# A change to a kernel

A Trainium2 kernel in raw Bass. Each change is traced through the code before it is run; then its result is given, and at the end why.

## The inputs

From the reference program:

~~~python
kernel_name = 'mk_perceiver_d1_seqx_r2_57d936'
~~~

The reference program's inputs, by name, type and shape:

~~~text
x: float32 [1, 512, 1024]
ctx_2048: float32 [1, 8192, 1024]
mask_BxSx4224_bf0: bool [1, 512, 2112]
L0_xattn_wq: float32 [1024, 1024]
L0_xattn_wk: float32 [1024, 1024]
L0_xattn_wv: float32 [1024, 1024]
L0_xattn_wo: float32 [1024, 1024]
L0_attn_Wq: float32 [1024, 1024]
L0_attn_bq: float32 [1024]
L0_attn_Wk: float32 [1024, 1024]
L0_attn_bk: float32 [1024]
L0_attn_Wv: float32 [1024, 1024]
L0_attn_bv: float32 [1024]
L0_ffn_ln_gamma: float32 [1024]
L0_ffn_ln_beta: float32 [1024]
L0_ffn_spline_bases: float32 [64, 16, 16]
L0_ffn_spline_slopes: float32 [64, 16, 16]
L0_ffn_output_scale: float32 [64]
~~~

## The kernel

This version passes the check below. Parts that the changes do not touch are left out, as marked.

~~~python
from contextlib import ExitStack
import concourse.bass as bass
from concourse import mybir
F32 = mybir.dt.float32
F32R = mybir.dt.float32r
ALU = mybir.AluOpType
ACT = mybir.ActivationFunctionType
X = mybir.AxisListType.X
P = 128
T = 512
D = 1024
NT = T // P
NC = D // P
KV = 8192
NB = KV // T
HALF = 512
HEADS = 16
HD = D // HEADS
TOPK = 62
TILES = 64
CLUSTERS = 8
SLICE = D // TILES
# ... lines 23 to 30 left out
WQ, WK, WV = 0, 4, 8
# ... lines 32 to 35 left out
WO = V15 + 2
SV, SQ, SK = WO + 4, WO + 8, WO + 12
T_X = 0
T_P = 8
T_O = T_P + 4 * (NB + 1)
T_Y = T_O + 8
A_Q, A_K, A_V, A_O, A_SV, A_SQ, A_SK = (8 * n for n in range(7))
# ... lines 43 to 48 stand in the diff
    def link(self, ins):
        self.n += 1
        ins.then_inc(self.sem, 1)
        self.eng.wait_ge(self.sem, self.n)
def program(nc, x_in, k_in, v_in, wq, wk, wv, wo, sv, sq, sk, bq, bk, bv, gamma, beta, bases, slopes, scale, out):
    with ExitStack() as ctx:
        def sb(name, shape, dt=F32):
            return ctx.enter_context(nc.sbuf_tensor(name, shape, dt))
        def sem(name):
            return ctx.enter_context(nc.semaphore(name))
        psum = ctx.enter_context(nc.psum_tensor("psum", [P, 8, 512], F32))
        xT = sb("xT", [P, 2, NC, T], F32R)
        qT = sb("qT", [P, 2, NC, T], F32R)
        slot = sb("slot", [P, 4, 2, 2048], F32R)
        klo = sb("klo", [P, NC, T], F32R)
        xres = sb("xres", [P, NT, D])
        oacc = sb("oacc", [P, NT, D])
# ... lines 66 to 72 stand in the diff
        top8 = sb("top8", [HEADS, 8])
        bqc = sb("bqc", [P, NC])
        bkc = sb("bkc", [P, NC])
        steps = sb("steps", [P, GRID])
        stat = sb("stat", [P, NT, 2, 6])
        mv = sb("mv", [P, NT, 2])
        var = sb("var", [P, NT])
        rs0 = sb("rs0", [P, NT])
        rsq = sb("rsq", [P, NT, 3])
# ... lines 82 to 96 left out
        tsc = sb("tsc", [P, TILES])
# ... lines 98 to 101 left out
        slo = sb("slo", [TILES, 3, SLICE])
        pT = xT[:, :, 0:4, :]
        pT_last = xT[:, :, 4:8, :]
        oT = qT
        qa = slot[:, 2:4].rearrange("p s h n -> p (s h n)").rearrange("p (h t) -> p h t", h=HEADS)
        qstack = qT[:].rearrange("p s c t -> p (s c) t")
        kstack = qa
        val = oacc
        qf = prob[:, 0:2]
# ... lines 111 to 117 stand in the diff
        local = slot[0:HEADS, 0, 0, 1536:2048]
        spread = slot[0:TILES, 1, 1, D:2 * D]
        ssign = slot[:, 0, 1, D:2 * D]
        signs = slot[:, 1, 0, 0:D]
        ones = slot[0:TILES, 1, 0, D:D + P]
        onehot = slot[:, 1, 1, 0:NT * TILES].rearrange("p (i t) -> p i t", i=NT)
        gam = raw[:, 0, 0:D]
        bet = raw[:, 0, D:2 * D]
# ... lines 126 to 135 left out
        x_full = [sem(f"x_full{t}") for t in range(NT)]
        raw_full = [sem(f"raw_full{s}") for s in range(2)]
        consts_full = sem("consts_full")
        tables_full = sem("tables_full")
        bv_full = sem("bv_full")
        affine_full = sem("affine_full")
        piece_hi, piece_lo = sem("piece_hi"), sem("piece_lo")
        half_used = sem("half_used")
        ln_var, ln_pow, ln_ready, xn_ready = sem("ln_var"), sem("ln_pow"), sem("ln_ready"), sem("xn_ready")
        t_full, t_hi, t_lo = sem("t_full"), sem("t_hi"), sem("t_lo")
        proj_ready, proj_hi, proj_out = sem("proj_ready"), sem("proj_hi"), sem("proj_out")
        s_ready, row_max, bias_ready = sem("s_ready"), sem("row_max"), sem("bias_ready")
        prev_kept, p_ready, alpha_ready = sem("prev_kept"), sem("p_ready"), sem("alpha_ready")
        alpha_taken, l_scaled, l_done = sem("alpha_taken"), sem("l_scaled"), sem("l_done")
        pv_ready, o_done = sem("pv_ready"), sem("o_done")
        state_zero = sem("state_zero")
        consts_ready = sem("consts_ready")
        pool_step = sem("pool_step")
# ... lines 154 to 159 stand in the diff
        ht_full, ht_out, ho_ready, ho_taken = sem("ht_full"), sem("ht_out"), sem("ho_ready"), sem("ho_taken")
        spread_ready, ssign_full, ssign_ready = sem("spread_ready"), sem("ssign_full"), sem("ssign_ready")
        xln_ready, base_ready = sem("xln_ready"), sem("base_ready")
        xff_ready, gamma_done = sem("xff_ready"), sem("gamma_done")
        xf_ready, sign_ready = sem("xf_ready"), sem("sign_ready")
        mm_ready, mm_full, mm_taken = sem("mm_ready"), sem("mm_full"), sem("mm_taken")
        wide_ready = sem("wide_ready")
        gath_ready, rows_picked, picked = sem("gath_ready"), sem("rows_picked"), sem("picked")
        tile_done, stored = [sem(f"tile_done{i}") for i in range(NT)], sem("stored")
# ... lines 169 to 175 left out
        def vrows(s0, kt, h, dh):
            at = (kt % 2) * D + dh * HALF
            return slot[:, s0 + kt // 2, h, at:at + HALF]
        def consumed(eng, m):
            kind, i = divmod(m, 4)
            if kind in (0, 1, 5, 6):
                eng.wait_ge(proj_ready, 8 * kind + 2 * (i + 1))
            elif i % 2:
                eng.wait_ge(proj_ready, 8 * kind + 2 * (i + 1))
            else:
                eng.wait_ge(half_used, 2 * (kind - 2) + i // 2 + 1)
        @block.sync
        def _(sp):
            def piece(par, src):
                sp.dma_start(raw[:, par, :], src).then_inc(raw_full[par], 16)
            def weight(n, w, i):
                if n >= 2:
                    sp.wait_ge(piece_lo, n - 1)
                piece(n % 2, w[i])
            for t in range(NT):
                sp.dma_start(xres[:, t, :], x_in[t * P:(t + 1) * P, :]).then_inc(x_full[t], 16)
# ... lines 197 to 199 left out
            sp.dma_start(bkc[:], bk).then_inc(consts_full, 16)
# ... lines 201 to 209 left out
            def keys(n_lo, b):
                for i in range(2):
                    sp.wait_ge(piece_lo, n_lo + i)
                    piece(i, k_in[b, i] if isinstance(b, int) else k_in[bass.ds(b, 1), i].rearrange("b p n -> (b p) n"))
            def values(n_lo, b):
                for i in range(2):
                    sp.wait_ge(piece_lo, n_lo + i)
# ... lines 217 to 235 left out
            sp.wait_ge(piece_lo, SK + 4)
            sp.dma_start(gam, gamma.partition_broadcast(P)).then_inc(affine_full, 16)
            sp.dma_start(bet, beta.partition_broadcast(P)).then_inc(affine_full, 16)
            for i in (0, 1, 2, 3):
                sp.wait_ge(tile_done[i], 1)
                sp.dma_start(out[i * P:(i + 1) * P, :], xres[:, i, :]).then_inc(stored, 16)
            sp.wait_ge(stored, 16 * NT)
        @block.gpsimd
        def _(pool):
            chain = Tally(pool, pool_step)
            chain.link(nc.gpsimd.memset(ident[:], 0.0))
            nc.gpsimd.affine_select(out=ident[:], in_=ident[:], compare_op=ALU.not_equal, fill=1.0, base=0,
                                    pattern=[[-1, P]], channel_multiplier=1).then_inc(consts_ready, 1)
            nc.gpsimd.memset(power[:], -0.5).then_inc(consts_ready, 1)
            def rsqrt(k, n):
# ... lines 251 to 277 stand in the diff
            nc.gpsimd.memset(o32[:, 0:320], FAR)
            nc.gpsimd.memset(o32[:, 320:576], 0.0)
            nc.gpsimd.memset(o32[:, 576:896], FAR).then_inc(outside_ready, 1)
            pool.wait_ge(outside_ready, 1)
            def flags(u):
                i, h = divmod(u, HEADS)
# ... lines 284 to 287 left out
                nc.gpsimd.tensor_scalar(flag[0:HEADS, u % FLAGS, :], local[:, i * P:(i + 1) * P].bitcast(F32),
                                        ident[0:HEADS, h:h + 1], 1.0, ALU.mult, ALU.mult).then_inc(flag_ready, 1)
                pool.wait_ge(flag_ready, u + 1)
            def affine(i):
# ... lines 292 to 294 left out
                nc.gpsimd.tensor_tensor(xff, xff, gam, ALU.mult).then_inc(gamma_done, 1)
                pool.wait_ge(gamma_done, i + 1)
                nc.gpsimd.tensor_tensor(xff, xff, bet, ALU.add).then_inc(xf_ready, 1)
                pool.wait_ge(xf_ready, i + 1)
            def base(i):
                pool.wait_ge(xln_ready, i + 1)
                nc.gpsimd.tensor_tensor(xres[:, i, :], xres[:, i, :], xln, ALU.add).then_inc(base_ready, 1)
# ... lines 302 to 320 left out
            for i in range(2):
                pool.wait_ge(wide_ready, i + 1)
                nc.gpsimd.tensor_tensor(xres[:, i, :], xres[:, i, :], wide[i], ALU.add).then_inc(tile_done[i], 1)
                pool.wait_ge(tile_done[i], 1)
        @block.scalar
        def _(act):
            def split(par, full, dst):
                act.wait_ge(raw_full[par], full)
                nc.scalar.copy(dst, raw[:, par, :]).then_inc(piece_hi, 1)
            def weight(n, s, used=None):
                if used is not None:
                    consumed(act, used - 1)
                split(n % 2, 16 * (n // 2 + 1), slot[:, s, 0, :])
            def natural(e, dst, t, hf, bank0=4, ring=2):
                act.wait_ge(t_full, e + 1)
                nc.scalar.copy(dst[:, 0, 4 * hf:4 * hf + 4, t * P:(t + 1) * P],
                               psum[:, bank0 + e % ring, :].rearrange("p (c t) -> p c t", c=4)).then_inc(t_hi, 1)
            def normalise(k, t):
                act.wait_ge(ln_ready, k + 1)
                nc.scalar.activation(oacc[:, t, :], xres[:, t, :], ACT.Identity, bias=rsq[:, t, 0:1],
                                     scale=rsq[:, t, 2:3]).then_inc(xn_ready, 1)
            for t in range(NT + 1):
                if t < NT:
                    normalise(t, t)
# ... lines 345 to 352 stand in the diff
                nc.scalar.copy(dst, psum[:, bank_of(a), :]).then_inc(proj_hi, 1)
            for j in range(4):
                for m in range(2):
                    hi_of(A_Q + 2 * j + m, qT[:, 0, 2 * j + m, :])
                n = WQ + j + 2
# ... lines 358 to 375 left out
            def v_self(eh, t):
                act.wait_ge(proj_ready, A_V + 4 * eh + t + 1)
                nc.scalar.copy(vrows(2, t, 0, eh), psum[:, 4 * (1 - eh) + t, :]).then_inc(proj_hi, 1)
            def turn(e, kt, dst=pT):
                act.wait_ge(t_full, e + 1)
                nc.scalar.copy(dst[:, 0, kt, :], psum[:, 4 + kt % 2, :]).then_inc(t_hi, 1)
# ... lines 382 to 437 left out
            def q_hi(j):
                act.wait_ge(f_ready, j + 1)
                nc.scalar.copy(qstack[0:HD, 2 * j, :], qf[0:HD, j % 2, :])
                nc.scalar.copy(qstack[HD:P, 2 * j + 1, :], qf[HD:P, j % 2, :]).then_inc(fh_ready, 1)
            def k_hi(j):
                act.wait_ge(f_ready, NC + j + 1)
                nc.scalar.copy(kstack[0:HD, 2 * j, :], qf[0:HD, j % 2, :])
                nc.scalar.copy(kstack[HD:P, 2 * j + 1, :], qf[HD:P, j % 2, :]).then_inc(fh_ready, 1)
                nc.scalar.copy(kstack[HD:P, 2 * j, :], qf[0:HD, j % 2, :])
                nc.scalar.copy(kstack[0:HD, 2 * j + 1, :], qf[HD:P, j % 2, :]).then_inc(f_lo, 1)
            for i in range(4):
                weight(SQ + i, (2 + i) % 4, 16 + i + 1)
            for j in range(NC):
# ... lines 451 to 467 stand in the diff
                    act.wait_ge(ho_taken, 2 * (u // HEADS - 1))
                nc.scalar.activation(hprob[u % 3][:], psum[:, u % 3, :], ACT.Exp, bias=hbias[:, u % 4:u % 4 + 1],
                                     scale=S_SCALE, accum_out=hsum[:, (u // HEADS) % 2, u % HEADS:u % HEADS + 1]
                                     ).then_inc(hp_ready, 1)
            def head_turn(u):
# ... lines 473 to 475 left out
                nc.scalar.copy(hpT[:, u % 2, :], psum[:, 3, :]).then_inc(ht_out, 1)
            def sign(i):
                act.wait_ge(xf_ready, i + 1)
                nc.scalar.activation(signs, xff, ACT.Sign).then_inc(sign_ready, 1)
# ... lines 480 to 485 stand in the diff
                    head_exp(u)
                if u == 9:
                    act.wait_ge(ssign_full, 1)
                    nc.scalar.copy(ssign, psum[:, 6:8, :].rearrange("p a t -> p (a t)")).then_inc(ssign_ready, 1)
            sign(NT - 1)
        @block.vector
        def _(dve):
            chain = Tally(dve, dve_step)
            V = nc.vector
            def split_lo(n, par, dst, hi):
                dve.wait_ge(piece_hi, n + 1)
                V.tensor_tensor(dst, raw[:, par, :], hi.bitcast(F32), ALU.subtract).then_inc(piece_lo, 1)
            def weight(n, s):
                split_lo(n, n % 2, slot[:, s, 1, :], slot[:, s, 0, :])
# ... lines 500 to 502 left out
            def variance(n):
                dve.wait_ge(dve_step, chain.n)
                chain.link(V.bn_aggr(mv[:, n, :], stat[:, n].rearrange("p g s -> p (g s)")))
                V.tensor_scalar(var[:, n:n + 1], mv[:, n, 1:2], EPS, None, ALU.add).then_inc(ln_var, 1)
            def stats(src, n):
                for g in range(2):
                    half_stats(src, n, g)
                variance(n)
            def root(k, n):
                dve.wait_ge(ln_pow, k + 1)
                a, b, c = (rsq[:, n, m:m + 1] for m in range(3))
                chain.link(V.scalar_tensor_tensor(out=a, in0=rs0[:, n:n + 1], scalar=var[:, n:n + 1],
# ... lines 515 to 528 stand in the diff
                at = (4 * hf, 4 * hf + 4)
                V.tensor_tensor(dst[:, 1, at[0]:at[1], t * P:(t + 1) * P],
                                psum[:, bank0 + e % ring, :].rearrange("p (c t) -> p c t", c=4),
                                dst[:, 0, at[0]:at[1], t * P:(t + 1) * P].bitcast(F32),
                                ALU.subtract).then_inc(t_lo, 1)
            V.memset(nbias[:], BIG)
            V.memset(lsum[:], 0.0)
            for g in range(GRID):
# ... lines 537 to 554 stand in the diff
                V.tensor_tensor(dst, psum[:, bank_of(a), :], hi.bitcast(F32), ALU.subtract).then_inc(proj_out, 1)
            for j in range(4):
                for m in range(2):
                    lo_of(A_Q + 2 * j + m, qT[:, 1, 2 * j + m, :], qT[:, 0, 2 * j + m, :])
                weight(WQ + j + 2, j % 2)
            dve.wait_ge(t_full, T_X + 8)
# ... lines 561 to 565 left out
            def row_bias(u, q, j, first=False):
                dve.wait_ge(s_ready, u + 1)
                V.tensor_reduce(rmax[:, q:q + 1], psum[:, q, :], X, ALU.max).then_inc(row_max, 1)
# ... lines 569 to 575 left out
            def row_sums(j):
                dve.wait_ge(alpha_ready, 4 * (j + 1))
                V.tensor_tensor(lsum[:], lsum[:], alpha[:], ALU.mult).then_inc(l_scaled, 1)
                dve.wait_ge(l_scaled, j + 1)
                V.tensor_tensor(lsum[:], lsum[:], rsum[:], ALU.add).then_inc(l_done, 1)
            def v_self(eh, t):
                dve.wait_ge(proj_hi, A_V + 4 * eh + t + 1)
                V.tensor_tensor(vrows(2, t, 1, eh), psum[:, 4 * (1 - eh) + t, :], vrows(2, t, 0, eh).bitcast(F32),
                                ALU.subtract).then_inc(proj_out, 1)
            def out_add(j, g):
                dh, q = divmod(g, NT)
                dve.wait_ge(pv_ready, 8 * j + g + 1)
                o = oacc[:, q, dh * HALF:(dh + 1) * HALF]
                V.scalar_tensor_tensor(out=o, in0=o, scalar=alpha_o[:, q:q + 1], in1=psum[:, 6 + g % 2, :],
                                       op0=ALU.mult, op1=ALU.add).then_inc(o_done, 1)
            def turn_lo(e, kt, dst=pT):
                dve.wait_ge(t_hi, e + 1)
                V.tensor_tensor(dst[:, 1, kt, :], psum[:, 4 + kt % 2, :], dst[:, 0, kt, :].bitcast(F32),
                                ALU.subtract).then_inc(t_lo, 1)
# ... lines 595 to 673 left out
            def residual(eh, t):
                dve.wait_ge(proj_ready, A_O + 4 * eh + t + 1)
                r = xres[:, t, eh * HALF:(eh + 1) * HALF]
                V.scalar_tensor_tensor(out=r, in0=psum[:, 4 * eh + t, :], scalar=linv[:, t:t + 1], in1=r,
                                       op0=ALU.mult, op1=ALU.add).then_inc(proj_out, 1)
            for t in range(NT):
                residual(0, t)
            dve.wait_ge(proj_out, A_O + NT)
            for t in range(NT):
                half_stats(xres[:, t, :], t, 0)
            for i in range(2):
                weight(SV + i, (2 + i) % 4)
            dve.wait_ge(t_full, T_Y)
            for t in range(NT + 2):
                if t < NT:
                    residual(1, t)
# ... lines 690 to 697 stand in the diff
            for i in range(2, 4):
                weight(SV + i, (2 + i) % 4)
            dve.wait_ge(tables_full, 48)
            chain.link(V.tensor_reduce(slo[:, 0, :], tables[:, 1, :].rearrange("p (j g) -> p j g", j=SLICE), X,
                                       ALU.add))
            V.tensor_scalar(slo[:, 1, :], slo[:, 0, :], 0.0, None, ALU.is_gt)
            chain.link(V.tensor_scalar(slo[:, 2, :], slo[:, 0, :], 0.0, None, ALU.is_lt))
            chain.link(V.tensor_tensor(slo[:, 1, :], slo[:, 1, :], slo[:, 2, :], ALU.subtract))
            dve.wait_ge(bv_full, 16)
            def values(eh, t):
                dve.wait_ge(proj_ready, A_SV + 4 * eh + t + 1)
                V.tensor_tensor(val[:, t, eh * HALF:(eh + 1) * HALF], psum[:, 4 * (1 - eh) + t, :],
                                bvb[:, eh * HALF:(eh + 1) * HALF], ALU.add).then_inc(proj_out, 1)
# ... lines 711 to 716 left out
            dve.wait_ge(proj_out, A_SQ)
            weight(SQ + 3, 1)
            def biased(j, a, bias):
                dve.wait_ge(proj_ready, a + 1)
                if j >= 2:
                    dve.wait_ge(f_lo_of[j - 2][0], f_lo_of[j - 2][1])
                    if j - 2 < NC:
                        dve.wait_ge(sq_ready, j - 1)
                V.tensor_scalar(qf[:, j % 2, :], psum[:, 6 + j % 2, :], bias, None,
                                ALU.add).then_inc(f_ready, 1)
                dve.wait_ge(f_ready, j + 1)
            f_lo_of = [(fh_ready, j + 1) for j in range(NC)] + [(f_lo, j + 1) for j in range(NC)]
            def q_lo(j):
                biased(j, A_SQ + j, bqc[:, j:j + 1])
                dve.wait_ge(fh_ready, j + 1)
                V.tensor_tensor(qstack[HD:P, 2 * j, :], qf[0:HD, j % 2, :], qstack[0:HD, 2 * j, :].bitcast(F32),
# ... lines 733 to 740 stand in the diff
                V.tensor_tensor(klo[HD:P, j, :], qf[HD:P, j % 2, :], kstack[HD:P, 2 * j + 1, :].bitcast(F32),
                                ALU.subtract).then_inc(proj_out, 1)
            dve.wait_ge(consts_full, 32)
            for j in range(NC):
                q_lo(j)
                if j in (5, 7):
                    weight(SK + (j - 5) // 2, (j - 5) // 2)
            def top_round(r):
                chain.link(V.max(out=top8[:], in_=norms))
# ... lines 750 to 774 stand in the diff
                if u >= 4:
                    dve.wait_ge(hp_ready, u - 3)
                V.tensor_scalar(hbias[:, u % 4:u % 4 + 1], hmax[:, u % 2:u % 2 + 1], -S_SCALE, None,
                                ALU.mult).then_inc(hbias_ready, 1)
            def heads_out(i, hf):
                dve.wait_ge(ho_ready, HEADS * i + 8 * hf + 8)
                chain.link(V.reciprocal(hinv[:], hsum[:, i % 2, 8 * hf:8 * hf + 8]))
# ... lines 782 to 788 left out
                V.tensor_tensor(r, r, tmp, ALU.add).then_inc(ho_taken, 1)
                dve.wait_ge(ho_taken, 2 * i + hf + 1)
            def route(i, step):
# ... lines 792 to 801 left out
                elif step == 2:
                    normalise(xres[:, i, :], xln, k, n, xln_ready)
                elif step == 3:
                    dve.wait_ge(xln_ready, i + 1)
                    stats(xln, n + 1)
                elif step == 4:
# ... lines 808 to 814 stand in the diff
                                           op1=ALU.add).then_inc(xf_ready, 1)
                elif step == 6:
                    dve.wait_ge(sign_ready, i + 1)
                    if i == 0:
                        dve.wait_ge(ssign_ready, 1)
                    chain.link(V.tensor_tensor(signs, signs.bitcast(F32), ssign.bitcast(F32), ALU.mult))
# ... lines 821 to 845 left out
                elif step == 12:
# ... lines 847 to 853 left out
                    V.scalar_tensor_tensor(out=mmx[:, 1, :], in0=oh32, scalar=small[:, 3:4], in1=tsc[:],
                                           op0=ALU.mult, op1=ALU.subtract).then_inc(mm_ready, 1)
            def extremes(i):
                dve.wait_ge(mm_full, i + 1)
                bank = psum[0:TILES, turn_bank(i), :]
                V.tensor_reduce(tmm[:, 0, i:i + 1], bank[:, P:2 * P], X, ALU.min)
                V.tensor_reduce(tmm[:, 1, i:i + 1], bank[:, 2 * P:3 * P], X, ALU.max)
                V.tensor_copy(ohT[:, i, :], bank[:, 0:P]).then_inc(mm_taken, 1)
            beside = {4: (1,), 5: (2,), 6: (3,), 7: (4,), 13: (6,), 14: (7,), 15: (8,)}
# ... lines 863 to 869 stand in the diff
                    dve.wait_ge(ho_taken, 2 * i + 1)
                    route(i, 0)
                if i >= 1:
                    if h == 3:
                        heads_out(i - 1, 1)
                    for step in beside.get(h, ()):
# ... lines 876 to 928 left out
            for i in range(NT):
                t3 = [P, TILES, SLICE]
                V.tensor_tensor(wide[i].rearrange("p (t j) -> p t j", t=TILES),
                                onehot[:, i, :].bitcast(F32).unsqueeze(2).to_broadcast(t3),
                                u[:, i, :].unsqueeze(1).to_broadcast(t3), ALU.mult).then_inc(wide_ready, 1)
                if i >= 2:
                    dve.wait_ge(wide_ready, i + 1)
                    V.tensor_tensor(xres[:, i, :], xres[:, i, :], wide[i], ALU.add).then_inc(tile_done[i], 1)
        @block.tensor
        def _(pe):
            def mm3(dst, st, mov, first, last):
                for n, (a, c) in enumerate(((0, 0), (0, 1), (1, 0))):
                    ins = nc.tensor.matmul(dst, st(a), mov(c), start=first and n == 0, stop=last and n == 2)
                return ins
            def natural(e, src, t, hf, bank0=4, ring=2):
                if ring == 2:
                    pe.wait_ge(t_lo, e - 1)
                for c in range(4):
                    at = (4 * hf + c) * P
                    ins = nc.tensor.transpose(psum[:, bank0 + e % ring, c * P:(c + 1) * P], src[:, t, at:at + P],
                                              ident[:])
                ins.then_inc(t_full, 1)
            pe.wait_ge(consts_ready, 1)
            for t in range(NT):
# ... lines 953 to 965 stand in the diff
                    if side:
                        side(a)
            def rows(n, s, dh, bank0, src, ready):
                pe.wait_ge(piece_lo, n + 1)
                w = wrows(s)
# ... lines 971 to 976 stand in the diff
                        ins.then_inc(proj_ready, 1)
                if dh == 0:
                    ins.then_inc(half_used, 1)
            pe.wait_ge(t_lo, 8)
            for j in range(4):
                columns(WQ + j, j % 2, A_Q + 2 * j, lambda a: pe.wait_ge(proj_out, a - 1) if a >= 2 else None)
            for j in range(4):
                columns(WK + j, j % 2, A_K + 2 * j, lambda a: pe.wait_ge(proj_out, a - 1))
            def scores(u, q, s0):
                for c in range(NC):
                    ins = mm3(psum[:, q, :], lambda h: qT[:, h, c, q * P:(q + 1) * P], lambda h: kchunk(s0, c, h),
                              c == 0, c == NC - 1)
                ins.then_inc(s_ready, 1)
            def own_values(t, eh, dh):
                if eh == 0 and dh == 0 and t == 2:
                    pe.wait_ge(proj_out, A_V)
# ... lines 993 to 996 left out
            def turn(e, kt):
                pe.wait_ge(t_lo, e - 1)
                for q in range(NT):
                    ins = nc.tensor.transpose(psum[:, 4 + kt % 2, q * P:(q + 1) * P],
                                              prob[:, q, kt * P:(kt + 1) * P], ident[:])
                ins.then_inc(t_full, 1)
            rows(WV, 0, 0, 4, xT, lambda t: own_values(t, 0, 0))
            pe.wait_ge(proj_out, A_V)
# ... lines 1005 to 1008 left out
            pe.wait_ge(proj_out, A_V + 4)
            rows(WV + 3, 1, 1, 0, xT, lambda t: own_values(t, 1, 1))
            turn(T_P + 3, 3)
            def with_values(j, g, s0, free, src=pT):
                dh, q = divmod(g, NT)
                if free is not None:
                    pe.wait_ge(o_done, free)
                for kt in range(4):
                    ins = mm3(psum[:, 6 + g % 2, :], lambda h: src[:, h, kt, q * P:(q + 1) * P],
                              lambda h: vrows(s0, kt, h, dh), kt == 0, kt == 3)
                ins.then_inc(pv_ready, 1)
# ... lines 1020 to 1022 left out
            for q in range(NT):
                pe.wait_ge(piece_lo, K0 + 2)
                pe.wait_ge(proj_out, A_V + 4 + q + 1)
# ... lines 1026 to 1028 left out
            def block_scores(b, keys_lo):
                pe.wait_ge(piece_lo, keys_lo)
# ... lines 1031 to 1039 left out
            with pe.Fori(1, NB - 1) as b:
                block_scores(b, LOOP0 + 4 * (b - 1))
                pe.wait_ge(piece_lo, LOOP0 + 4 * (b - 1) + 2)
# ... lines 1043 to 1045 left out
            pe.wait_ge(piece_lo, V14 + 2)
# ... lines 1047 to 1053 left out
            pe.wait_ge(piece_lo, V15 + 2)
# ... lines 1055 to 1059 left out
            def wo_ready(t, eh, dh):
                if eh == 0 and dh == 0:
                    if t == 0:
                        pe.wait_ge(t_lo, T_O + 4)
                    if t >= 1:
                        q = t - 1
                        pe.wait_ge(o_done, 8 * NB + 4 + q + 1)
                        natural(T_O + 4 + q, oacc, q, 1)
                if eh == 0 and dh == 1 and t == 0:
                    pe.wait_ge(o_done, 8 * NB + 8)
                    natural(T_O + 7, oacc, 3, 1)
                if eh == 0 and dh == 1:
                    pe.wait_ge(t_lo, T_O + 5 + t)
# ... lines 1073 to 1080 stand in the diff
                    pe.wait_ge(proj_out, A_O + 4)
                for hf in range(2):
                    natural(T_Y + 2 * t + hf, oacc, t, hf, 0)
            for eh in range(2):
                for dh in range(2):
                    i = 2 * eh + dh
                    rows(WO + i, (2 + i) % 4, dh, 4 * eh, oT, lambda t: wo_ready(t, eh, dh))
            def sv_ready(t, eh, dh):
                if eh == 0 and dh == 0:
# ... lines 1090 to 1092 left out
                    pe.wait_ge(proj_out, A_O + 4 + t + 1)
            for eh in range(2):
                for dh in range(2):
                    i = 2 * eh + dh
                    rows(SV + i, (2 + i) % 4, dh, 4 * (1 - eh), xT, lambda t: sv_ready(t, eh, dh))
            def norm(j):
# ... lines 1099 to 1121 stand in the diff
                at = slice(i * P, (i + 1) * P)
                if i == 0:
                    pe.wait_ge(f_lo, h // 2 + 1)
                    pe.wait_ge(proj_out, A_SK + h // 2 + 1)
                if u >= 3:
                    pe.wait_ge(hp_ready, u - 2)
                dst = psum[:, u % 3, :]
                nc.tensor.matmul(dst, qstack[:, h, at], kstack[:, h, :], start=True, stop=False)
                nc.tensor.matmul(dst, qstack[half, h, at], klo[half, h // 2, :], start=False, stop=False)
                pe.wait_ge(flag_ready, u + 1)
                if u == 0:
                    pe.wait_ge(outside_ready, 1)
# ... lines 1134 to 1139 stand in the diff
                    pe.wait_ge(ht_out, u)
                for kt in range(4):
                    ins = nc.tensor.transpose(psum[:, 3, kt * P:(kt + 1) * P], hprob[u % 3][:, kt * P:(kt + 1) * P],
                                              ident[:])
                ins.then_inc(ht_full, 1)
            def head_values(u):
                i, h = divmod(u, HEADS)
# ... lines 1147 to 1153 left out
                for kt in range(4):
                    ins = nc.tensor.matmul(psum[:, 4 + 2 * (i % 2) + h // 8, (h % 8) * HD:(h % 8 + 1) * HD],
                                           hpT[:, u % 2, kt * P:(kt + 1) * P], val[:, kt, h * HD:(h + 1) * HD],
                                           start=(kt == 0), stop=(kt == 3))
                ins.then_inc(ho_ready, 1)
            def mm_turn(i):
                pe.wait_ge(mm_ready, i + 1)
                pe.wait_ge(ho_taken, 2 * (i + 2) if i + 1 < NT else 2 * i)
                if i >= 2:
                    pe.wait_ge(mm_taken, i - 1)
                bank = psum[0:TILES, turn_bank(i), :]
                nc.tensor.transpose(bank[:, 0:P], onehot[:, i, :].bitcast(F32), ident[:])
# ... lines 1166 to 1172 stand in the diff
                if u == 6:
                    pe.wait_ge(spread_ready, 1)
                    for s in range(2):
                        ins = nc.tensor.matmul(psum[:, 6 + s, :], ones, spread[:, s * HALF:(s + 1) * HALF],
                                               start=True, stop=True)
                    ins.then_inc(ssign_full, 1)
                if 2 <= u <= NU + 1:
# ... lines 1180 to 1182 left out
            pe.wait_ge(hp_ready, NU)
# ... lines 1184 to 1196 left out
            pe.wait_ge(ht_out, NU)
# ... lines 1198 to 1202 left out
def kernel(**inputs):
# ... lines 1204 to 1208 left out
    def columns(w):
        return np.ascontiguousarray(w.reshape(8, 128, 4, 256).transpose(2, 1, 0, 3)).reshape(4, 128, 2048)
# ... lines 1211 to 1236 left out
~~~

## The check

Each version is built for the chip and then run in the instruction-level simulator with its race detector on. The run must end, and the outputs must be finite and agree with the reference within bounds. A version can fail by a data race, a semaphore race, a deadlock, NaN or inf, wrong values, a read of memory that it has not written, or a refusal by the build. The simulator fills memory that was never written with NaN and refuses most reads of bytes that still belong to an earlier tile.

## Change 1, to the kernel above

~~~diff
--- before.py
+++ after.py
@@ -43,6 +43,7 @@
 NU = NT * HEADS
 FLAGS = 8
 AHEAD = 4
+FIRST = 3
 class Tally:
     def __init__(self, eng, sem):
         self.eng, self.sem, self.n = eng, sem, 0
@@ -66,7 +67,7 @@
         raw = sb("raw", [P, 2, 2048])
         prob = sb("prob", [P, 4, T])
         ident = sb("ident", [P, P])
-        heads = sb("heads", [P, NC, HEADS])
+        halves = sb("halves", [P, 2])
         tables = sb("tables", [TILES, 2, SLICE * GRID])
         gath = sb("gath", [TILES, 4])
         spare = sb("spare", [P, T])
@@ -111,7 +112,7 @@
         sqr = prob[:, 2:4]
         bvb = prob[:].rearrange("p a t -> p (a t)")[:, 0:D]
         norms = spare[0:HEADS, :]
-        hprob = [prob[:, 0], prob[:, 1], spare]
+        hprob = [spare, prob[:, 0], prob[:, 1]]
         hpT = prob[:, 2:4]
         outside = slot[:, 0, 0, 0:896]
         flag = slot[:, 0, 1, 0:FLAGS * P].rearrange("p (r q) -> p r q", r=FLAGS)
@@ -154,6 +155,7 @@
         dve_step = sem("dve_step")
         f_ready, fh_ready, f_lo = sem("f_ready"), sem("fh_ready"), sem("f_lo")
         sq_ready, norm_part = sem("sq_ready"), sem("norm_part")
+        norms_kept, norms_turned = sem("norms_kept"), sem("norms_turned")
         local_ready, outside_ready = sem("local_ready"), sem("outside_ready")
         flag_ready = sem("flag_ready")
         hs_ready, hbias_ready, hp_ready = sem("hs_ready"), sem("hbias_ready"), sem("hp_ready")
@@ -251,27 +253,38 @@
                 pool.wait_ge(ln_var, k + 1)
                 nc.gpsimd.tensor_tensor(rs0[:, n:n + 1], var[:, n:n + 1], power[:], ALU.pow).then_inc(ln_pow, 1)
                 pool.wait_ge(ln_pow, k + 1)
+            def shift(k, n):
+                rsqrt(k, n)
+                a, b, c = (rsq[:, n, m:m + 1] for m in range(3))
+                if k >= NT:
+                    pool.wait_ge(xn_ready, NT)
+                chain.link(nc.gpsimd.tensor_scalar(a, rs0[:, n:n + 1], var[:, n:n + 1], rs0[:, n:n + 1], ALU.mult,
+                                                   ALU.mult))
+                chain.link(nc.gpsimd.tensor_scalar(b, a, -0.5, 1.5, ALU.mult, ALU.add))
+                chain.link(nc.gpsimd.tensor_tensor(c, b, rs0[:, n:n + 1], ALU.mult))
+                nc.gpsimd.tensor_scalar(a, mv[:, n, 0:1], c, -1.0, ALU.mult, ALU.mult).then_inc(ln_ready, 1)
+                pool.wait_ge(ln_ready, k + 1)
             pool.wait_ge(consts_ready, 2)
             for t in range(NT):
-                rsqrt(t, t)
-            pool.wait_ge(piece_hi, 1)
-            nc.gpsimd.tensor_tensor(slot[:, 0, 1, :], raw[:, 0, :], slot[:, 0, 0, :].bitcast(F32),
-                                    ALU.subtract).then_inc(piece_lo, 1)
-            pool.wait_ge(piece_lo, 1)
-            chain.link(nc.gpsimd.memset(heads[:], 0.0))
-            for j in range(NC):
-                nc.gpsimd.memset(heads[0:HD, j, 2 * j:2 * j + 1], 1.0)
-                ins = nc.gpsimd.memset(heads[HD:P, j, 2 * j + 1:2 * j + 2], 1.0)
-            ins.then_inc(consts_ready, 1)
+                shift(t, t)
+            chain.link(nc.gpsimd.memset(halves[:], 0.0))
+            nc.gpsimd.memset(halves[0:HD, 0:1], 1.0)
+            nc.gpsimd.memset(halves[HD:P, 1:2], 1.0).then_inc(consts_ready, 1)
             pool.wait_ge(consts_ready, 3)
             for t in range(NT):
-                rsqrt(NT + t, t)
+                shift(NT + t, t)
             for j in range(NC):
                 pool.wait_ge(f_ready, j + 1)
                 if j >= 2:
                     pool.wait_ge(norm_part, j - 1)
                 nc.gpsimd.tensor_tensor(sqr[:, j % 2], qf[:, j % 2], qf[:, j % 2], ALU.mult).then_inc(sq_ready, 1)
                 pool.wait_ge(sq_ready, j + 1)
+            for i in range(2, 4):
+                pool.wait_ge(piece_hi, SK + i + 1)
+                pool.wait_ge(piece_lo, SK + i)
+                nc.gpsimd.tensor_tensor(slot[:, i % 2, 1, :], raw[:, i % 2, :], slot[:, i % 2, 0, :].bitcast(F32),
+                                        ALU.subtract).then_inc(piece_lo, 1)
+                pool.wait_ge(piece_lo, SK + i + 1)
             consumed(pool, 26)
             o32 = outside.bitcast(F32)
             chain.link(nc.gpsimd.memset(flag[:].bitcast(F32), 0.0))
@@ -345,8 +358,6 @@
                 if t >= 1:
                     for hf in range(2):
                         natural(T_X + 2 * (t - 1) + hf, xT, t - 1, hf, 0, NC)
-                if t == 2:
-                    weight(WQ, 0)
             weight(WQ + 1, 1)
             def hi_of(a, dst):
                 act.wait_ge(proj_ready, a + 1)
@@ -451,17 +462,17 @@
                 q_hi(j)
                 if j in (5, 7):
                     weight(SK + (j - 5) // 2, (j - 5) // 2, 23 + (j - 5) // 2)
-            for j in range(NC):
+            for j in range(NC - 1):
                 k_hi(j)
                 if j in (1, 3):
                     weight(SK + 2 + j // 2, j // 2, 25 + j // 2)
             def head_exp(u):
                 act.wait_ge(hbias_ready, u + 1)
-                if u < 2:
-                    act.wait_ge(f_lo, NC - 1 + u)
-                    act.wait_ge(proj_out, A_SK + NC - 1 + u)
-                if u == 2:
+                if u == 0:
                     act.wait_ge(local_ready, 1)
+                if u in (1, 2):
+                    act.wait_ge(f_lo, NC - 2 + u)
+                    act.wait_ge(proj_out, A_SK + NC - 2 + u)
                 if u >= 3:
                     act.wait_ge(ht_full, u - 2)
                 if u % HEADS == 0 and u >= 2 * HEADS:
@@ -480,6 +491,8 @@
             for u in range(NU + 2):
                 if u >= HEADS and u < NU and u % HEADS == 12:
                     sign(u // HEADS - 1)
+                if u == 2:
+                    k_hi(NC - 1)
                 if u >= 2:
                     head_turn(u - 2)
                 if u < NU:
@@ -515,14 +528,9 @@
                                                   in1=rs0[:, n:n + 1], op0=ALU.mult, op1=ALU.mult))
                 chain.link(V.tensor_scalar(b, a, -0.5, 1.5, ALU.mult, ALU.add))
                 chain.link(V.tensor_tensor(c, b, rs0[:, n:n + 1], ALU.mult))
-                return a, c
-            def shift(k, n):
-                if k >= NT:
-                    dve.wait_ge(xn_ready, NT)
-                a, c = root(k, n)
-                V.tensor_scalar(a, mv[:, n, 0:1], c, -1.0, ALU.mult, ALU.mult).then_inc(ln_ready, 1)
+                return c
             def normalise(src, dst, k, n, done):
-                _, c = root(k, n)
+                c = root(k, n)
                 V.tensor_scalar(dst, src, mv[:, n, 0:1], c, ALU.subtract, ALU.mult).then_inc(done, 1)
             def natural(e, dst, t, hf, bank0=4, ring=2):
                 dve.wait_ge(t_hi, e + 1)
@@ -537,18 +545,15 @@
                 V.memset(steps[:, g:g + 1], float(g))
             V.memset(oacc[:, :, :].rearrange("p a b -> p (a b)")[:, 0:1], 0.0).then_inc(state_zero, 1)
             dve.wait_ge(state_zero, 1)
-            for t in range(NT + 1):
-                if t < NT:
-                    dve.wait_ge(x_full[t], 16)
-                    stats(xres[:, t, :], t)
-                if t >= 1:
-                    shift(t - 1, t - 1)
-                if t >= 2:
-                    for hf in range(2):
-                        natural(T_X + 2 * (t - 2) + hf, xT, t - 2, hf, 0, NC)
-            for hf in range(2):
-                natural(T_X + 6 + hf, xT, 3, hf, 0, NC)
-            dve.wait_ge(piece_lo, 1)
+            for t in range(NT):
+                dve.wait_ge(x_full[t], 16)
+                stats(xres[:, t, :], t)
+            dve.wait_ge(raw_full[0], 16)
+            V.tensor_copy(slot[:, 0, 0, :], raw[:, 0, :]).then_inc(piece_hi, 1)
+            weight(WQ, 0)
+            for t in range(NT):
+                for hf in range(2):
+                    natural(T_X + 2 * t + hf, xT, t, hf, 0, NC)
             weight(WQ + 1, 1)
             def lo_of(a, dst, hi):
                 dve.wait_ge(proj_hi, a + 1)
@@ -690,8 +695,6 @@
                     dve.wait_ge(proj_out, A_O + 4 + t + 1)
                     half_stats(xres[:, t, :], t, 1)
                     variance(t)
-                if 1 <= t <= NT:
-                    shift(NT + t - 1, t - 1)
                 if t >= 2:
                     for hf in range(2):
                         natural(T_Y + 2 * (t - 2) + hf, xT, t - 2, hf, 0)
@@ -733,8 +736,9 @@
                                 ALU.subtract)
                 V.tensor_tensor(qstack[0:HD, 2 * j + 1, :], qf[HD:P, j % 2, :],
                                 qstack[HD:P, 2 * j + 1, :].bitcast(F32), ALU.subtract).then_inc(proj_out, 1)
+            def k_bias(j):
+                biased(NC + j, A_SK + j, bkc[:, j:j + 1])
             def k_lo(j):
-                biased(NC + j, A_SK + j, bkc[:, j:j + 1])
                 dve.wait_ge(fh_ready, NC + j + 1)
                 V.tensor_tensor(klo[0:HD, j, :], qf[0:HD, j % 2, :], kstack[0:HD, 2 * j, :].bitcast(F32),
                                 ALU.subtract)
@@ -750,25 +754,32 @@
                 if (r + 1) * 8 > TOPK:
                     chain.link(V.memset(top8[:, TOPK - 8 * r:8], -1.0))
                 chain.link(V.match_replace(out=norms, in_to_replace=top8[:], in_values=norms, imm_value=-1.0))
-            for j in range(NC):
-                k_lo(j)
+            rounds = {2: ((1,), (2,)), 3: ((3,), (4,)), 4: ((5,), (6,)), 5: ((7,), ())}
+            for j in range(NC - 1):
+                k_bias(j)
                 if j == 0:
                     dve.wait_ge(norm_part, NC)
-                    chain.link(V.tensor_copy(norms, psum[0:HEADS, 2, :]))
-                if j in (1, 3):
-                    weight(SK + 2 + j // 2, j // 2)
-                for r in {0: (0, 1), 1: (2,), 2: (3, 4), 3: (5,), 4: (6, 7)}.get(j, ()):
+                    V.tensor_copy(tsc[:], psum[:, 2, 0:NT * HEADS]).then_inc(norms_kept, 1)
+                for r in rounds.get(j, ((), ()))[0]:
                     top_round(r)
-                if j == 6:
+                if j == 5:
                     V.memset(norms[:, 0:1], -1.0)
                     chain.link(V.memset(norms[:, T - 1:T], -1.0))
                     consumed(dve, 26)
                     V.tensor_scalar(local, norms, -1.0, None, ALU.not_equal).then_inc(local_ready, 1)
-            consumed(dve, 27)
-            V.tensor_tensor(spread.rearrange("p (t j) -> p t j", t=TILES),
-                            ident[0:TILES, 0:TILES].unsqueeze(2).to_broadcast([TILES, TILES, SLICE]),
-                            slo[:, 1, :].unsqueeze(1).to_broadcast([TILES, TILES, SLICE]), ALU.mult)
-            V.tensor_scalar(ones, ident[0:TILES, :], 0.0, 1.0, ALU.mult, ALU.add).then_inc(spread_ready, 1)
+                k_lo(j)
+                if j == 1:
+                    dve.wait_ge(norms_turned, 1)
+                    chain.link(V.tensor_copy(norms, psum[0:HEADS, 3, :]))
+                    top_round(0)
+                for r in rounds.get(j, ((), ()))[1]:
+                    top_round(r)
+            def slope_signs():
+                consumed(dve, 27)
+                V.tensor_tensor(spread.rearrange("p (t j) -> p t j", t=TILES),
+                                ident[0:TILES, 0:TILES].unsqueeze(2).to_broadcast([TILES, TILES, SLICE]),
+                                slo[:, 1, :].unsqueeze(1).to_broadcast([TILES, TILES, SLICE]), ALU.mult)
+                V.tensor_scalar(ones, ident[0:TILES, :], 0.0, 1.0, ALU.mult, ALU.add).then_inc(spread_ready, 1)
             def head_bias(u):
                 dve.wait_ge(hs_ready, u + 1)
                 chain.link(V.tensor_reduce(hmax[:, u % 2:u % 2 + 1], psum[:, u % 3, :], X, ALU.max))
@@ -808,7 +819,7 @@
                     normalise(xln, xff, k + 1, n + 1, xff_ready)
                 elif step == 5:
                     dve.wait_ge(affine_full, 32)
-                    _, c = root(k + 1, n + 1)
+                    c = root(k + 1, n + 1)
                     chain.link(V.scalar_tensor_tensor(out=xff, in0=xln, scalar=mv[:, n + 1, 0:1], in1=gam,
                                                       op0=ALU.subtract, op1=ALU.mult))
                     V.scalar_tensor_tensor(out=xff, in0=xff, scalar=c, in1=bet, op0=ALU.mult,
@@ -863,7 +874,12 @@
             beside_later = {0: (9,), 1: (10,), 2: (11,), 3: (12,)}
             for u in range(NU):
                 i, h = divmod(u, HEADS)
+                if u == 2:
+                    k_bias(NC - 1)
+                    k_lo(NC - 1)
                 head_bias(u)
+                if u == 3:
+                    slope_signs()
                 if h == 11:
                     heads_out(i, 0)
                 if h == 12:
@@ -953,13 +969,15 @@
                 pe.wait_ge(xn_ready, t + 1)
                 for hf in range(2):
                     natural(T_X + 2 * t + hf, oacc, t, hf, 0, NC)
-            def columns(n, s, a0, free, side=None):
+            def columns(n, s, a0, free, side=None, amid=None):
                 pe.wait_ge(piece_lo, n + 1)
                 w = wcols(s)
                 for m in range(2):
                     a = a0 + m
                     free(a)
                     for c in range(NC):
+                        if amid and c == NC // 2:
+                            amid(a)
                         ins = mm3(psum[:, bank_of(a), :], lambda h: w[:, h, c, m * P:(m + 1) * P],
                                   lambda h: xT[:, h, c, :], c == 0, c == NC - 1)
                     ins.then_inc(proj_ready, 1)
@@ -971,6 +989,8 @@
                 for t in range(NT):
                     ready(t)
                     for c in range(4):
+                        if n == WO + 3 and t == NT - 1 and c == 3:
+                            y_turn(0)
                         ins = mm3(psum[:, bank0 + t, :], lambda h: src[:, h, 4 * dh + c, t * P:(t + 1) * P],
                                   lambda h: w[:, h, c, :], dh == 0 and c == 0, dh == 1 and c == 3)
                     if dh == 1:
@@ -1073,8 +1093,6 @@
                 if eh == 1 and dh == 0 and t == 0:
                     pe.wait_ge(t_lo, T_Y)
                     pe.wait_ge(o_done, 8 * (NB + 1))
-                if eh == 1 and dh == 1 and t == 3:
-                    y_turn(0)
             def y_turn(t):
                 pe.wait_ge(xn_ready, NT + t + 1)
                 if t == 0:
@@ -1099,23 +1117,28 @@
                 pe.wait_ge(sq_ready, j + 1)
                 if j == 0:
                     pe.wait_ge(consts_ready, 3)
-                    pe.wait_ge(proj_out, A_SV + 7)
-                nc.tensor.matmul(psum[0:HEADS, 2, :], heads[:, j, :], sqr[:, j % 2, :], start=(j == 0),
-                                 stop=(j == NC - 1)).then_inc(norm_part, 1)
+                    pe.wait_ge(proj_out, A_SV + 8)
+                for t in range(NT):
+                    at = t * HEADS + 2 * j
+                    ins = nc.tensor.matmul(psum[:, 2, at:at + 2], sqr[:, j % 2, t * P:(t + 1) * P], halves[:],
+                                           start=True, stop=True)
+                ins.then_inc(norm_part, 1)
             def beside(a):
                 if a - A_SQ >= 1 and a < A_SK:
                     norm(a - A_SQ - 1)
                 if a == A_SK:
                     norm(NC - 1)
+                if a == A_SK + 1:
+                    pe.wait_ge(norms_kept, 1)
+                    for t in range(NT):
+                        ins = nc.tensor.transpose(psum[0:HEADS, 3, t * P:(t + 1) * P],
+                                                  tsc[:, t * HEADS:(t + 1) * HEADS], ident[:])
+                    ins.then_inc(norms_turned, 1)
             def head_bank_free(a):
                 if a < A_SQ + 2:
                     pe.wait_ge(proj_out, A_SV + 4)
                 else:
                     pe.wait_ge(f_ready, a - A_SQ - 1)
-            for j in range(4):
-                columns(SQ + j, (2 + j) % 4, A_SQ + 2 * j, head_bank_free, beside)
-            for j in range(4):
-                columns(SK + j, j % 2, A_SK + 2 * j, head_bank_free, beside)
             def head_scores(u):
                 i, h = divmod(u, HEADS)
                 half = slice(0, HD) if h % 2 == 0 else slice(HD, P)
@@ -1134,6 +1157,14 @@
                 first = (NT - 1 - i) * P
                 nc.tensor.matmul(dst, flag[:, u % FLAGS, :], outside[:, first:first + T], start=False,
                                  stop=True).then_inc(hs_ready, 1)
+            def first_scores(a):
+                if a == A_SK + NC - 1:
+                    for u in range(FIRST):
+                        head_scores(u)
+            for j in range(4):
+                columns(SQ + j, (2 + j) % 4, A_SQ + 2 * j, head_bank_free, beside)
+            for j in range(4):
+                columns(SK + j, j % 2, A_SK + 2 * j, head_bank_free, beside, first_scores)
             def head_turn(u):
                 pe.wait_ge(hp_ready, u + 1)
                 if u >= 1:
@@ -1166,7 +1197,7 @@
                 nc.tensor.transpose(bank[:, P:2 * P], mmx[:, 0, :], ident[:])
                 nc.tensor.transpose(bank[:, 2 * P:3 * P], mmx[:, 1, :], ident[:]).then_inc(mm_full, 1)
             for u in range(NU + 3):
-                if u < NU:
+                if FIRST <= u < NU:
                     if u % HEADS == 6 and u >= 2 * HEADS:
                         mm_turn(u // HEADS - 2)
                     head_scores(u)
~~~

### Trace

1. Hunks in order.
   - `FIRST = 3`.
   - `heads` [P,8,16] becomes `halves` [P,2].
   - `hprob` is rotated to `[spare, prob0, prob1]`.
   - New semaphores `norms_kept` and `norms_turned`.
   - Pool gains `shift` (`rsq`, `ln_ready`) and the low halves of SK+2 and SK+3 (`slot`, `piece_lo`), and loses the low half of WQ piece 0.
   - ACT loses `weight(WQ, 0)` (`piece_hi`), moves `k_hi(7)` to u == 2, and changes its `head_exp` waits.
   - DVE loses `shift`, gains the high copy of WQ piece 0 (`piece_hi`), reorders `natural`, and drops `dve.wait_ge(piece_lo, 1)`.
   - DVE splits `k_lo` into `k_bias` and `k_lo`, re-times the top-k rounds, keeps norms in `tsc`, and moves the last key chunk and the slope signs into the head loop.
   - PE gets `amid`, a later `y_turn(0)`, norms as [token, 2] columns of bank 2, transposes into bank 3, and the first three scores inside `columns(SK+3)`.

2. Pool `shift`. `a = rs0*var*rs0`, `b = -0.5a+1.5`, `c = b*rs0`, `a = -mean*c` is the removed arithmetic, and both pointer scalars are fp32. `mv` is written by a linked `bn_aggr` before the `var` instruction that carries `ln_var`, so `pool.wait_ge(ln_var, k + 1)` covers both. Each dependent Pool step is linked. For k >= 4, `pool.wait_ge(xn_ready, NT)` protects the ACT reads of `rsq`. `ln_ready` now has a single producer. Closed.

3. `halves`. The zero fill is linked, then two memsets follow and only the second increments `consts_ready`. Could the first still be open? The Trainium skill's GPSIMD page says an instruction completes when all eight cores are done, and each core takes its instructions in order. The count of 3 therefore covers the first memset too. `norm(0)` waits for it.

4. WQ piece 0. DVE now issues:
   `dve.wait_ge(raw_full[0], 16)`
   `V.tensor_copy(slot[:, 0, 0, :], raw[:, 0, :]).then_inc(piece_hi, 1)`
   `weight(WQ, 0)`, which is `dve.wait_ge(piece_hi, 0 + 1)` and then a subtract reading `slot[:, 0, 0, :]`.
   ACT issues `weight(WQ + 1, 1)`, which waits only `raw_full[1]` >= 16, copies to slot 1 and does `.then_inc(piece_hi, 1)`. The question is whether ACT's increment can arrive before DVE's, so that the wait for 1 is met by the wrong one.

5. What precedes ACT's increment: `normalise(0..3)`, then `natural` for e = 0..7, each waiting `t_full`. `t_full` comes from PE, which waits `xn_ready`; with ring = NC the `t_lo` wait is skipped (`if ring == 2`). `xn_ready` needs `ln_ready` 4 from Pool, and that needs `ln_var` 4, the last `variance` on DVE. DVE's copy stands after that `variance`. From there ACT's path (Pool, ACT, PE, ACT) and DVE's path (`raw_full[0]`, copy) run side by side with no edge between them.

6. Could the DMAs give an edge? `weight` on SP waits only for n >= 2, so pieces 0 and 1 go out with no wait on DVE. They signal different semaphores, and the Trainium skill's DMA page says nothing orders DMAs across the engines and completion is not FIFO. Nothing in the DMAs puts ACT's copy after DVE's copy, so ACT can raise `piece_hi` to 1 first.

7. Consequence: the wait for 1 can be met by ACT's increment while DVE's copy is still in flight. The subtract then reads its own engine's output. The VectorE page states that a same-engine read-after-write needs a semaphore, and this one no longer names its producer. Before the change ACT made both `piece_hi` increments in its own order, so 1 always meant piece 0. The next wait, for 2, needs both increments and is sound. For contrast, the new Pool code does `pool.wait_ge(piece_lo, SK + i)` before adding to a semaphore that DVE raises; `piece_hi` gets no such wait. This is a finding.

8. Pool's SK+2 and SK+3. ACT's copy follows `consumed` of SK+0 and SK+1, so slots 0 and 1 are free. Pool waits `piece_hi` SK+3 and `piece_lo` SK+2, and DVE's last piece is SK+1, raising `piece_lo` to SK+2. Order is fixed. PE's `columns(SK+2)` waits `piece_lo` SK+3. ACT's copy of SK+2 needs `k_bias(1)` (`proj_ready` 50), which exists by then. No cycle.

9. Norms. `at = t*16 + 2j` gives [token, head] in 64 columns, which `tsc` holds. Each two-column matmul has start and stop, and by the PSUM page a start clears bits and not data, so earlier columns survive. The four transposes give [16, 512] in bank 3. `proj_out` A_SV+8 frees banks 2 and 3. PE's wait for `norms_kept` at a = 49 needs `k_bias(0)` (`proj_ready` 49) and `norm_part` 8, both issued earlier by PE. The later producers of `tsc` are left out.

10. Top-k. Round 0 runs at j = 1, rounds 1 and 2 at j = 2, 3 and 4 at j = 3, 5 and 6 at j = 4, 7 at j = 5. All eight run in order before `local`. `consumed(dve, 26)` needs `proj_ready` 54, already met by `k_bias(5)`.

11. Early scores. At a = 55, c = 4, PE has signalled `proj_ready` 55. `head_scores(0..2)` need `f_lo` and `proj_out` for chunks 0 and 1, plus flags, which need `local` at j = 5. All are reachable. Scores use banks 0..2 and the open accumulation is in a bank of the 6/7 pair. `k_bias(7)` at u = 2 waits `proj_ready` 56, which comes after three scores that need nothing from DVE's u = 2. ACT's `k_hi(7)` follows `head_exp(1)`, which needs `hbias_ready` 2, `f_lo` 7 and `proj_out` A_SK+7, all supplied earlier. No deadlock.

12. `hprob`. u = 0 writes `spare` after `local_ready`. u = 1 writes prob0 after `k_hi(6)` and `k_lo(6)`. u = 2 writes prob1 after chunk 7 (`f_lo` 8, `proj_out` A_SK+8). Each closes.

13. `slope_signs` at u = 3: `proj_ready` 56 is met, and PE asks for `spread_ready` only at u = 6. DVE's reads of banks 6 and 7 precede `spread_ready`. The moved `y_turn(0)` still waits `xn_ready` 5 and `proj_out` A_O+4, and writes banks 0 and 1 while bank 7 accumulates.

14. Weighing. Deadlock, values and memory close on the printed lines. The one fault is in the opening phase: `piece_hi` has two unordered producers, and DVE's wait for 1 can be met by either. The ambiguity is present on every schedule, even where DVE's increment lands first in time. The stale read behind it is only possible. The forecast is a semaphore race on `piece_hi`. The remaining doubt is whether the detector objects when the timed run happens to meet the right increment.

Verdict before the run: it fails with a semaphore race (chance of passing: 17 in 100).

### Result

The version failed with a semaphore race.

~~~text
SemaphoreRace: Activation (I-611) increments semaphore 110:piece_hi from 1 to 2 and is not ordered after DVE (I-1458)'s wait for it >= 1, which can be met by DVE (I-1456) (incremented it to 1) and also by this update: on hardware the wait may pass after either.
~~~

## Trying a fix

Steps 4 to 7 found this: Activation I-611 is the copy of `weight(WQ + 1, 1)`, DVE I-1456 the new copy of piece 0, and I-1458 holds the wait of semaphore 110, `piece_hi`, for 1. ACT's increment must come after DVE's.

~~~diff
--- before.py
+++ after.py
@@ -359,4 +359,5 @@
                     for hf in range(2):
                         natural(T_X + 2 * (t - 1) + hf, xT, t - 1, hf, 0, NC)
+            act.wait_ge(piece_hi, 1)
             weight(WQ + 1, 1)
             def hi_of(a, dst):
~~~

ACT has raised nothing on `piece_hi` before the new wait, so only DVE's copy can meet it, and ACT's increment then follows the one DVE's wait counts. No cycle arises: that copy needs the statistics and `raw_full[0]`, nothing from ACT. Counts stay the same, and Pool already guards its `piece_lo` increments. The remaining doubt is a second fault in the norms, early scores or left-out users of `tsc`, which the first stop hid. Chance of passing: 83 in 100.

The patched version passed the check.

The run confirms that no race remains in the simulator and that the rest of the change holds there; the patched version was not run on a chip. The patch cures the fault: ACT's increment now follows the one DVE's wait counted. It gives up the overlap of ACT's copy of piece 1 with DVE's copy of piece 0. No run tested the other hunks alone.

## Why change 1 failed

For a wait for at least a count, another increment is safe when it is ordered after the wait, or after the increments that the wait counted; here it was ordered after neither. In the earlier kernel ACT made both `piece_hi` increments in its own order, so 1 always meant piece 0.

The result on a chip could be harmed (not run): if ACT's increment lands before DVE's, the low half of WQ piece 0 could be wrong.

The trace in hindsight. Steps 4 to 7 decided it.

Step 5 is false in one detail: "`normalise(0..3)`, then `natural` for e = 0..7". The ACT loop interleaves them: `natural` e = 0 to 3 come at t = 1 and t = 2, before `normalise(3)` at t = 3. `weight(WQ + 1, 1)` still follows all of them, so the finding stands.

Recounted and correct: 50, 54 and 56 for `proj_ready`, and 7 and 8 for `f_lo`.

Step 6 rests partly on left-out lines, since the calls that issue pieces 0 and 1 are not printed; step 9 leaves the later use of `tsc` open, and step 11 lacks part of `flags`. The message settles the doubt of step 6, since it finds no order between ACT's increment and the wait; the patched version's pass settles the other two, for the simulator only.

To carry over. When a change moves one increment of a shared counting semaphore to another engine, check that every other producer's next increment is ordered after the waits on the lower count, or after the increments those waits counted. Reaching the right number is not enough if a different engine's increment can supply it.
